# A change to a kernel

A Trainium2 kernel in Tile for eight cores. Each change is traced through the code before it is run; then its result is given, and at the end why.

## The kernel

This version passes the check below. Parts that the changes do not touch are left out, as marked.

~~~python
import concourse.bass as bass
import concourse.tile as tile
from concourse import mybir
from concourse.masks import make_identity
from contextlib import ExitStack
from concourse.libnrt import PhysicalAddress, get_dma_mask_from_physical, logical_to_physical_core_id
F32 = mybir.dt.float32
BF = mybir.dt.bfloat16
I32 = mybir.dt.int32
U32 = mybir.dt.uint32
ACT = mybir.ActivationFunctionType
ALU = mybir.AluOpType
AX = mybir.AxisListType
GROUPS = [4, 4, 4, 2, 1, 1]
def input_shard_spec():
    return {
        "x": (("core_a", "core_b"), None, None),
        "ctx_512": (("core_a", "core_b"), None, None),
    }
def kernel(tc, ins, outs):
    nc = tc.nc
    x = ins["x"]
    ctx = ins["ctx_512"]
    out = outs[0]
    V = nc.vector
    S = nc.scalar
    T = nc.tensor
    with ExitStack() as es:
        cpool = es.enter_context(tc.sbuf_pool(name="const", bufs=1))
        wpool = es.enter_context(tc.sbuf_pool(name="wts", bufs=1))
        ppool = es.enter_context(tc.sbuf_pool(name="persist", bufs=1))
        psA = es.enter_context(tc.psum_pool(name="psA", bufs=1))
        acc = [psA.tile([128, 512], F32, name=f"acc{t}") for t in range(2)]
        U = [psA.tile([128, 2, 256], F32, name=f"U{c}") for c in range(3)]
        M = [psA.tile([128, 512], F32, name=f"M{k}") for k in range(3)]
        gbanks = [u[:].rearrange("p a b -> p (a b)") for u in U] + [m[:] for m in M]
        gcount = [0]
        def gbank():
            gcount[0] += 1
            return gbanks[(gcount[0] - 1) % 6]
        ges = ExitStack()
        gpool = ges.enter_context(tc.sbuf_pool(name="gat", bufs=1))
        tpool = ges.enter_context(tc.sbuf_pool(name="tmp", bufs=2))
        xt = gpool.tile([128, 4, 512], BF, name="xt")
        for t in range(4):
            nc.scalar.dma_start(out=xt[:, t, :], in_=x[0, t * 128:(t + 1) * 128, :])
        ctxn = gpool.tile([128, 4, 128], BF, name="ctxn")
        nc.sync.dma_start(out=ctxn[:], in_=ctx[0].rearrange("(c p) f -> p c f", p=128))
        w0 = gpool.tile([128, 8, 64], BF, name="w0")
        nc.sync.dma_start(out=w0[:], in_=ins["L0_xattn_W0"].rearrange("h f o -> f h o"))
        bb = gpool.tile([1, 2, 512], BF, name="bb")
        nc.sync.dma_start(out=bb[:, 0], in_=ins["L0_xattn_b0"].rearrange("h o -> (h o)").unsqueeze(0))
        nc.sync.dma_start(out=bb[:, 1], in_=ins["L0_xattn_b1"].rearrange("h o -> (h o)").unsqueeze(0))
        gwn = gpool.tile([16, 512], BF, name="gwn")
# ... lines 55 to 60 stand in the diff
        nc.sync.dma_start(out=xo[:], in_=x[0, bass.ds(offs, 256), :].rearrange("(t p) d -> p t d", p=128))
        offpe = (nc.tensor.partition_id() % 2) * 256
        su = wpool.tile([128, 4, 1408], BF, name="su")
        sd = wpool.tile([128, 6, 512], BF, name="sd")
        nc.sync.dma_start_transpose(out=su[:], in_=ins["L0_ffn_shared_up_w"][:, :])
        for i in range(2):
            nc.sync.dma_start_transpose(out=sd[:, 3 * i:3 * i + 2, :], in_=ins["L0_ffn_shared_down_w"][:, 352 * i:352 * i + 256])
            nc.sync.dma_start_transpose(out=sd[:, 3 * i + 2:3 * i + 3, :], in_=ins["L0_ffn_shared_down_w"][:, 352 * i + 224:352 * i + 352])
        eus, eds, where = [], [], []
        uw, dw = ins["L0_ffn_expert_up_w"], ins["L0_ffn_expert_down_w"]
        def load_group(pool, gi):
            e0 = sum(GROUPS[:gi])
            k = GROUPS[gi]
            eu = pool.tile([128, 4, k * 704], BF, name=f"eu{gi}")
            ed = pool.tile([128, 3, k * 512], BF, name=f"ed{gi}")
            nc.sync.dma_start_transpose(out=eu[:], in_=uw[e0:e0 + k].rearrange("e h d -> (e h) d"))
            dv = dw[e0:e0 + k].rearrange("e d h -> (e d) h")
            nc.sync.dma_start_transpose(out=ed[:, 0:2, :], in_=dv[:, 0:256])
            nc.sync.dma_start_transpose(out=ed[:, 2:3, :], in_=dv[:, 224:352])
            eus.append(eu)
            eds.append(ed)
            where.extend((gi, j) for j in range(k))
        for gi in range(3):
            load_group(wpool, gi)
        zz = cpool.tile([128, 512], BF, name="zz")
        nc.gpsimd.memset(zz[:], 0.0)
        ident = cpool.tile([128, 128], BF, name="ident")
# ... lines 88 to 93 stand in the diff
        nc.gpsimd.affine_select(out=triu[:], in_=ones[:], pattern=[[1, 128]], compare_op=ALU.is_gt,
                                fill=0.0, base=0, channel_multiplier=-1)
        iota1 = cpool.tile([128, 256], BF, name="iota1")
        nc.gpsimd.iota(iota1[:], [[1, 256]], base=1, channel_multiplier=0, allow_small_or_imprecise_dtypes=True)
        iota16 = cpool.tile([128, 16], F32, name="iota16")
        nc.gpsimd.iota(iota16[:], [[1, 16]], base=0, channel_multiplier=0, allow_small_or_imprecise_dtypes=True)
        m32 = cpool.tile([128, 1], F32, name="m32")
        nc.gpsimd.memset(m32[:], 1.0)
        nc.gpsimd.memset(m32[0:32], 0.0)
        low = cpool.tile([128, 4, 4], F32, name="low")
        nc.gpsimd.memset(low[:], 1.0)
        nc.gpsimd.affine_select(out=low[:], in_=low[:], pattern=[[1, 4], [-1, 4]], compare_op=ALU.is_gt,
                                fill=0.0, base=0, channel_multiplier=0)
        y = ppool.tile([128, 2, 512], F32, name="y")
        xn = ppool.tile([128, 2, 512], BF, name="xn")
        xnT = ppool.tile([128, 4, 256], BF, name="xnT")
        posm = ppool.tile([128, 2, 16], F32, name="posm")
        cw = ppool.tile([128, 2, 16], F32, name="cw")
        ci = ppool.tile([1, 2, 16], I32, name="ci")
        sgu = [ppool.tile([128, 3, 2, 256], BF, name=f"sgu{k}") for k in range(2)]
        xgs = [ppool.tile([128, 4, 256], BF, name=f"xg{k}") for k in range(2)]
        Ps = [ppool.tile([128, 2, 256], BF, name=f"P{k}") for k in range(2)]
        yys = [ppool.tile([128, 2, 512], BF, name=f"yy{k}") for k in range(2)]
        for k in range(2):
            nc.gpsimd.memset(sgu[k][:], 0.0)
            nc.gpsimd.memset(xgs[k][:], 0.0)
            nc.gpsimd.memset(Ps[k][:], 0.0)
            nc.gpsimd.memset(yys[k][:, 1], 0.0)
        oh = gpool.tile([128, 4, 512], BF, name="oh")
        ohT = gpool.tile([128, 4, 512], BF, name="ohT")
        zT = gpool.tile([128, 512], BF, name="zT")
        h = gpool.tile([128, 4, 4, 128], BF, name="h")
        gT = gpool.tile([128, 4, 256], BF, name="gT")
# ... lines 127 to 132 stand in the diff
        def elu_act(ps):
            r = tpool.tile([128, 512], F32, name="elu_r")
            S.activation(out=r[:], in_=ps, func=ACT.Relu, scale=-1.0)
            S.activation(out=r[:], in_=r[:], func=ACT.Exp, scale=-1.0)
            return r
        ms_ = tc.manual_schedule(engines={mybir.EngineType.PE, mybir.EngineType.Activation, mybir.EngineType.DVE, mybir.EngineType.Pool})
        es.enter_context(ms_)
        dgs, zps, hps, rel = {}, {}, {}, {}
# ... lines 141 to 146 stand in the diff
            rc = tpool.tile([128, 1], F32, name="rc")
            V.reciprocal(rc[:], cnt[:])
            dg = tpool.tile([128, 128], BF, name="dg")
            V.tensor_scalar(out=dg[:], in0=ident[:], scalar1=rc[:], scalar2=None, op0=ALU.mult)
            dgs[t] = dg
        def stB(t):
            b = gbank()
            for c in range(4):
                T.matmul(b[:, c * 128:(c + 1) * 128], lhsT=oh[:, t, c * 128:(c + 1) * 128], rhs=dgs[t][:], start=True, stop=True)
            S.copy(ohT[:, :, t * 128:(t + 1) * 128], b.rearrange("p (a b) -> p a b", a=4))
        def stC(t):
            b = gbank()
            for c in range(4):
                T.matmul(b[:, 0:128], lhsT=ctxn[:, c, :], rhs=ohT[:, c, t * 128:(t + 1) * 128], start=(c == 0), stop=(c == 3))
            V.tensor_copy(zT[:, t * 128:(t + 1) * 128], b[:, 0:128])
        def stD(t):
            b = gbank()
            T.matmul(b, lhsT=ones[0:1, :], rhs=bb[:, 0], start=True, stop=False)
            T.matmul(b, lhsT=zT[:, t * 128:(t + 1) * 128], rhs=w0[:].rearrange("p h o -> p (h o)"), start=False, stop=True)
            rel[t] = (elu_act(b), b)
        def stE(t):
# ... lines 168 to 173 stand in the diff
        stA(1)
        warm(1)
        stC(0)
        stB(1)
        stD(0)
        stA(2)
        stC(1)
        stB(2)
        stD(1)
        stE(0)
        stA(3)
        stC(2)
        stB(3)
        stD(2)
        stE(1)
        stC(3)
        b = gbank()
        for c in range(4):
            T.matmul(b[:, c * 16:(c + 1) * 16], lhsT=gwn[:, c * 128:(c + 1) * 128], rhs=ident[:16, :16], start=True, stop=True)
        stD(3)
# ... lines 194 to 207 stand in the diff
        for f in range(2):
            (S.copy if f else V.tensor_copy)(gT[:, 2 * f:2 * f + 2, :].rearrange("p a b -> p (a b)"), gp[f])
        b = gbank()
        for c in range(4):
            T.matmul(b[:, 0:16], lhsT=ones[:], rhs=gwb[:, c, :], start=(c == 0), stop=(c == 3))
        S.copy(csb[:], b[:, 0:16])
        warm(2)
        mv = tpool.tile([128, 2, 2], F32, name="mv")
        ve = tpool.tile([128, 2], F32, name="ve")
        rs = tpool.tile([128, 2], F32, name="rs")
        sh = tpool.tile([128, 2], I32, name="sh")
        q = tpool.tile([128, 2], F32, name="q")
        u = tpool.tile([128, 2, 2], F32, name="u")
        nmean = tpool.tile([128, 2], F32, name="nmean")
        nb = tpool.tile([128, 2], F32, name="nb")
        v = tpool.tile([128, 2, 16], F32, name="v")
        raws = []
        yTs = []
        def l1a(t):
            for f in range(4):
                T.matmul(ops_[t].rearrange("q (h o) -> q h o", o=64), lhsT=gT[:, f, t * 128:(t + 1) * 128], rhs=w1[:, :, f, :], start=False, stop=(f == 3))
            r = elu_act(ops_[t])
            e1 = tpool.tile([128, 512], F32, name="e1")
            V.scalar_tensor_tensor(out=e1[:], in0=r[:], scalar=-1.0, in1=ops_[t], op0=ALU.add, op1=ALU.max)
            V.tensor_tensor(out=y[:, t, :], in0=e1[:], in1=xo[:, t, :], op=ALU.add)
            st = tpool.tile([128, 6], F32, name="st")
            V.bn_stats(out=st[:], in_=y[:, t, :])
            V.bn_aggr(out=mv[:, t], in_=st[:])
        def l1b(t):
            yp = gbank()
            for c in range(4):
                T.transpose(yp[:, c * 128:(c + 1) * 128], y[:, t, c * 128:(c + 1) * 128], identf[:])
            yT = tpool.tile([128, 4, 128], F32, name="yT")
            S.copy(yT[:].rearrange("p a b -> p (a b)"), yp)
            yTs.append(yT)
        def l1c(t):
            raw = gbank()[:, 0:16]
            for c in range(4):
                T.matmul(raw, lhsT=yTs[t][:, c, :], rhs=gw[:, c, :], start=(c == 0), stop=(c == 3))
# ... lines 247 to 340 stand in the diff
            load_group(wpool2, gi)
        fp = es.enter_context(tc.sbuf_pool(name="ffn", bufs=2))
        mi = [0]
        def bank():
            mi[0] += 1
            return M[mi[0] % 3]
        OC = [0, 128, 224]
        def glu(c, a, par, rA=None):
            sg, uc = sgu[par][:, c, 0, :], sgu[par][:, c, 1, :]
            fa = (lambda ap: ap.shape_from_register(rA)) if rA is not None else (lambda ap: ap)
            S.activation(out=fa(sg), in_=fa(U[c][:, 0, :]), func=ACT.Silu)
            if c == 2:
                S.activation(out=fa(uc), in_=fa(U[c][:, 1, :]), func=ACT.Copy, scale=m32[:])
            else:
                S.activation(out=fa(uc), in_=fa(U[c][:, 1, :]), func=ACT.Copy)
            V.tensor_tensor(out=a[:, c], in0=sg, in1=uc, op=ALU.mult)
        def sup(i):
            a = fp.tile([128, 3, 256], BF, name="a")
            for c in range(3):
                for gu in range(2):
                    r0 = 352 * i + OC[c] + 704 * gu
                    for d in range(4):
                        T.matmul(U[c][:, gu, :], lhsT=su[:, d, r0:r0 + 128], rhs=xnT[:, d, :], start=(d == 0), stop=(d == 3))
                glu(c, a, i)
            return a
        def sdown(i, a):
            for t in range(2):
                for c in range(3):
                    T.matmul(acc[t][:], lhsT=a[:, c, t * 128:(t + 1) * 128], rhs=sd[:, 3 * i + c, :],
                             start=(i == 0 and c == 0), stop=False, skip_group_check=True)
        def reg(eng, which, e, idx):
            hi = 512 if which else 256
            _, (r,) = nc.values_load_multi_w_load_instructions(
                ci[0:1, which, e:e + 1], engines=[eng.engine], min_val=1, max_val=hi,
                skip_runtime_bounds_check_because="counts of 256 tokens, clamped to at least 1 where they are made")
            sr = eng.shape_register(idx)
            eng.move_shape([sr], [[(1, r)]])
            return sr
        def prep(e):
            n_pe = reg(T, 0, e, 2 * e)
            n_dve = reg(V, 0, e, e)
            P = Ps[e % 2]
            dgw = fp.tile([128, 2, 128], BF, name="dgw")
            for t in range(2):
                nc.gpsimd.tensor_scalar(out=dgw[:, t, :], in0=ident[:], scalar1=cw[:, t, e:e + 1], scalar2=None, op0=ALU.mult)
                V.tensor_scalar(out=P[:, t, :], in0=iota1[:], scalar1=posm[:, t, e:e + 1], scalar2=None, op0=ALU.is_equal)
            return n_pe, n_dve, dgw
        def gather(e, pr):
            n_pe, n_dve, dgw = pr
            xg, P = xgs[e % 2], Ps[e % 2]
            for d2 in range(2):
                b = bank()
                for k in range(2):
                    d = 2 * d2 + k
                    for t in range(2):
                        T.matmul(b[:, k * 256:(k + 1) * 256].shape_from_register(n_pe), lhsT=xn[:, t, d * 128:(d + 1) * 128],
                                 rhs=P[:, t, :].shape_from_register(n_pe), start=(t == 0), stop=(t == 1))
                for k in range(2):
                    V.tensor_copy(xg[:, 2 * d2 + k, :].shape_from_register(n_dve), b[:, k * 256:(k + 1) * 256].shape_from_register(n_dve))
            b = bank()
            for g in range(2):
                for t in range(2):
                    T.matmul(b[:, g * 256 + t * 128:g * 256 + (t + 1) * 128], lhsT=P[:, t, g * 128:(g + 1) * 128], rhs=dgw[:, t, :], start=True, stop=True)
            PT = fp.tile([128, 2, 256], BF, name="PT", bufs=3)
            V.tensor_copy(PT[:].rearrange("p a b -> p (a b)"), b[:])
            return PT
        def eup(e, pr):
            n_pe = pr[0]
            n_act = reg(S, 0, e, 2 * e)
            gi, j = where[e]
            w = eus[gi]
            xg = xgs[e % 2]
            a = fp.tile([128, 3, 256], BF, name="a")
            for c in range(3):
                for gu in range(2):
                    r0 = 704 * j + 352 * gu + OC[c]
                    for d in range(4):
                        T.matmul(U[c][:, gu, :].shape_from_register(n_pe), lhsT=w[:, d, r0:r0 + 128],
                                 rhs=xg[:, d, :].shape_from_register(n_pe), start=(d == 0), stop=(d == 3))
                glu(c, a, e % 2, n_act)
            return a
        def edown(e, a):
            gi, j = where[e]
            w = eds[gi]
            yy = yys[e % 2]
            m_pe = reg(T, 1, e, 2 * e + 1)
            m_act = reg(S, 1, e, 2 * e + 1)
            b1, b2 = bank(), bank()
            for c in range(3):
                T.matmul(b1[:], lhsT=a[:, c, 0:128], rhs=w[:, c, j * 512:(j + 1) * 512], start=(c == 0), stop=(c == 2))
            S.copy(yy[:, 0], b1[:])
            for c in range(3):
                T.matmul(b2[:].shape_from_register(m_pe), lhsT=a[:, c, 128:256],
                         rhs=w[:, c, j * 512:(j + 1) * 512].shape_from_register(m_pe), start=(c == 0), stop=(c == 2))
            S.activation(out=yy[:, 1].shape_from_register(m_act), in_=b2[:].shape_from_register(m_act), func=ACT.Copy)
            return m_pe
        def scat(e, m_pe, PT):
            yy = yys[e % 2]
            for t in range(2):
                T.matmul(acc[t][:], lhsT=PT[:, 0, t * 128:(t + 1) * 128], rhs=yy[:, 0], start=False, stop=False, skip_group_check=True)
                T.matmul(acc[t][:].shape_from_register(m_pe), lhsT=PT[:, 1, t * 128:(t + 1) * 128],
                         rhs=yy[:, 1].shape_from_register(m_pe), start=False, stop=(e == 15), skip_group_check=True)
# ... lines 443 to 450 left out
        for e in range(16):
# ... lines 452 to 454 left out
            if late is not None:
# ... lines 456 to 461 left out
        mine = fp.tile([128, 2, 512], BF, name="mine", bufs=1)
        every = eus[0][:].rearrange("p a b -> p (a b)")[:, 0:8192].rearrange("p (t r d) -> p t r d", t=2, r=8)
        send_to_first(tc, nc, V, every, mine, y, acc, out)
def send_to_first(tc, nc, V, every, mine, y, acc, out):
    ov = out.rearrange("b (h t p) d -> p t (b h) d", h=2, t=2, p=128)
    with tc.collective(replica_groups=[list(range(8))], shared_outs=[every], sems=2) as cc:
        for t in range(2):
            V.tensor_tensor(out=mine[:, t, :], in0=y[:, t, :], in1=acc[t][:], op=ALU.add)
        for arm in tc.SwitchCoreId([mybir.EngineType.Pool], n=256):
            rank = arm.logical % 8
            phys = [logical_to_physical_core_id(arm.logical - rank + r, arm.node_id_4, trn_type="TRN2") for r in range(8)]
            first = PhysicalAddress.from_phys(phys[0])
            masks = [get_dma_mask_from_physical(p, phys[0]) for p in phys]
            for t in range(2):
                cc.remote_dma(every[:, t, rank, :], mine[:, t, :], remote_sem=cc.sems[t], pid=first.pnc, routing_id=first.rid,
                              dma_engine_mask=masks[rank])
            if rank == 0:
# ... lines 479 to 483 left out
~~~

## The check

Each version is built for the chip and then run in the instruction-level simulator with its race detector on. The run must end, and the outputs must be finite and agree with the reference within bounds. A version can fail by a data race, a semaphore race, a deadlock, NaN or inf, wrong values, a read of memory that it has not written, or a refusal by the build. The simulator fills memory that was never written with NaN and refuses most reads of bytes that still belong to an earlier tile. Tile gives a tile its slot at its first write; tiles of one tag take their slots in the order in which the code first writes them, while other ready work may be reordered; a deadlock over slots is found when the kernel is built.

## Change 1, to the kernel above

~~~diff
--- before.py
+++ after.py
@@ -55,6 +55,10 @@
         nc.sync.dma_start(out=gwn[:], in_=ins["L0_ffn_gate_w"][:, :])
         w1 = gpool.tile([128, 8, 4, 64], BF, name="w1")
         nc.sync.dma_start(out=w1[:], in_=ins["L0_xattn_W1"].rearrange("h (p c) o -> p h c o", c=4))
+        av = gpool.tile([8, 2, 2, 64], BF, name="av")
+        for l in range(2):
+            for k, nm in enumerate(("self", "neigh")):
+                nc.scalar.dma_start(out=av[:, l, k, :], in_=ins[f"L0_xattn_a_{nm}{l}"][:, :])
         pid = nc.sync.partition_id()
         offs = (pid % 2) * 256
         xo = ppool.tile([128, 2, 512], BF, name="xo")
@@ -88,6 +92,8 @@
         make_identity(nc, ident[:])
         ones = cpool.tile([128, 128], BF, name="ones")
         nc.gpsimd.memset(ones[:], 1.0)
+        onesf = cpool.tile([1, 128], F32, name="onesf")
+        nc.gpsimd.memset(onesf[:], 1.0)
         identf = cpool.tile([128, 128], F32, name="identf")
         nc.gpsimd.tensor_copy(identf[:], ident[:])
         triu = cpool.tile([128, 128], BF, name="triu")
@@ -127,6 +133,12 @@
         gw = gpool.tile([128, 4, 16], F32, name="gw")
         gwb = gpool.tile([128, 4, 16], BF, name="gwb")
         csb = gpool.tile([128, 16], F32, name="csb")
+        junk = gpool.tile([128, 512], BF, name="junk")
+        xm4 = gpool.tile([128, 4], F32, name="xm4")
+        xs2 = gpool.tile([128, 4], F32, name="xs2")
+        ssq = gpool.tile([128, 2, 4], F32, name="ssq")
+        viol = gpool.tile([128, 2], F32, name="viol")
+        flag = gpool.tile([1, 1], I32, name="flag")
         def warm(n):
             for _ in range(n):
                 T.matmul(acc[1][:], lhsT=zz[:, 0:128], rhs=zz[:], start=True, stop=True)
@@ -141,6 +153,7 @@
         def stA(t):
             mx = tpool.tile([128, 8], F32, name="mx")
             V.max(out=mx[:], in_=xt[:, t, :])
+            nc.gpsimd.tensor_copy(xm4[:, t:t + 1], mx[:, 0:1])
             cnt = tpool.tile([128, 1], F32, name="cnt")
             V.tensor_scalar(out=oh[:, t, :], in0=xt[:, t, :], scalar1=mx[:, 0:1], scalar2=0.0,
                             op0=ALU.is_equal, op1=ALU.add, accum_out=cnt[:])
@@ -168,6 +181,8 @@
             r, b = rel[t]
             V.scalar_tensor_tensor(out=h[:, t].rearrange("q c p -> q p c"), in0=r[:].rearrange("q (p c) -> q p c", c=4),
                                    scalar=-1.0, in1=b.rearrange("q (p c) -> q p c", c=4), op0=ALU.add, op1=ALU.max)
+        for t in range(4):
+            S.activation(out=junk[:], in_=xt[:, t, :], func=ACT.Square, accum_out=xs2[:, t:t + 1])
         warm(14)
         stA(0)
         stB(0)
@@ -194,14 +209,73 @@
         stE(2)
         S.copy(gw[:].rearrange("p a b -> p (a b)"), b[:, 0:64])
         S.copy(gwb[:].rearrange("p a b -> p (a b)"), b[:, 0:64])
+        wsq = gpool.tile([128, 8, 4, 64], BF, name="wsq")
+        w0sq = gpool.tile([128, 512], BF, name="w0sq")
+        asq = gpool.tile([8, 2, 128], F32, name="asq")
+        an2 = gpool.tile([8, 2], F32, name="an2")
+        wn2 = gpool.tile([1, 2, 8], F32, name="wn2")
+        kk = gpool.tile([1, 2], F32, name="kk")
+        S.activation(out=wsq[:].rearrange("p h c o -> p (h c o)"), in_=w1[:].rearrange("p h c o -> p (h c o)"), func=ACT.Square)
+        S.activation(out=w0sq[:], in_=w0[:].rearrange("p h o -> p (h o)"), func=ACT.Square)
+        S.activation(out=asq[:].rearrange("p l f -> p (l f)"), in_=av[:].rearrange("p l k o -> p (l k o)"), func=ACT.Square)
+        for c in range(4):
+            S.activation(out=junk[:, 0:128], in_=ctxn[:, c, :], func=ACT.Square, accum_out=ssq[:, 0, c:c + 1])
+        bw = [gbank(), gbank()]
+        def norms():
+            T.matmul(bw[0][0:1, :], lhsT=ones[:, 0:1], rhs=w0sq[:], start=True, stop=True)
+            for c in range(4):
+                T.matmul(bw[1][0:1, :].rearrange("p (h o) -> p h o", o=64), lhsT=ones[:, 0:1], rhs=wsq[:, :, c, :], start=(c == 0), stop=(c == 3))
+            for l in range(2):
+                V.tensor_reduce(out=wn2[:, l], in_=bw[l][0:1, :].rearrange("p (h o) -> p h o", o=64), axis=AX.X, op=ALU.add)
+            V.tensor_reduce(out=an2[:], in_=asq[:], axis=AX.X, op=ALU.add)
+        def check():
+            b = gbank()
+            for l in range(2):
+                T.matmul(b[0:1, 8 * l:8 * l + 8], lhsT=an2[:, l:l + 1], rhs=identf[0:8, 0:8], start=True, stop=True)
+            V.tensor_tensor(out=wn2[:].rearrange("p l h -> p (l h)"), in0=wn2[:].rearrange("p l h -> p (l h)"), in1=b[0:1, 0:16], op=ALU.mult)
+            V.tensor_reduce(out=kk[:], in_=wn2[:], axis=AX.X, op=ALU.max)
+            T.matmul(b[:, 16:18], lhsT=onesf[:], rhs=kk[:], start=True, stop=True)
+            bnd = tpool.tile([128, 2, 4], F32, name="bnd")
+            V.tensor_tensor(out=bnd[:], in0=ssq[:], in1=b[:, 16:18].unsqueeze(2).to_broadcast([128, 2, 4]), op=ALU.mult)
+            V.tensor_reduce(out=viol[:, 1:2], in_=bnd[:].rearrange("p l t -> p (l t)"), axis=AX.X, op=ALU.max)
+            V.tensor_scalar(out=viol[:, 1:2], in0=viol[:, 1:2], scalar1=117000.0, scalar2=None, op0=ALU.is_gt)
+            V.tensor_tensor(out=cl[:], in0=cl[:], in1=cr[:], op=ALU.is_lt)
+            V.tensor_reduce(out=viol[:, 0:1], in_=cl[:].rearrange("p k t -> p (k t)"), axis=AX.X, op=ALU.add)
+            V.tensor_tensor(out=viol[:, 1:2], in0=viol[:, 1:2], in1=viol[:, 0:1], op=ALU.add)
+            T.matmul(b[0:1, 32:33], lhsT=viol[:, 1:2], rhs=onesc[:], start=True, stop=True)
+            V.tensor_scalar(out=flag[:], in0=b[0:1, 32:33], scalar1=0.0, scalar2=None, op0=ALU.add)
+        onesc = gpool.tile([128, 1], F32, name="onesc")
+        G = nc.gpsimd
+        G.memset(onesc[:], 1.0)
+        p1 = gpool.tile([128, 4], F32, name="p1")
+        p2 = gpool.tile([128, 4], F32, name="p2")
+        cl = gpool.tile([128, 2, 4], F32, name="cl")
+        cr = gpool.tile([128, 2, 4], F32, name="cr")
+        half_ = gpool.tile([128, 4, 256], F32, name="half_")
+        G.tensor_tensor(out=half_[:], in0=xt[:, :, 0:256], in1=xt[:, :, 256:512], op=ALU.add)
+        w_ = 128
+        while w_ >= 1:
+            G.tensor_tensor(out=half_[:, :, 0:w_], in0=half_[:, :, 0:w_], in1=half_[:, :, w_:2 * w_], op=ALU.add)
+            w_ //= 2
+        xs1 = half_[:, :, 0]
+        G.tensor_scalar(out=p1[:], in0=xs1, scalar1=1.0 / 512, scalar2=None, op0=ALU.mult)
+        G.tensor_tensor(out=p2[:], in0=xm4[:], in1=p1[:], op=ALU.subtract)
+        G.tensor_tensor(out=p1[:], in0=p1[:], in1=p1[:], op=ALU.mult)
+        G.tensor_scalar(out=xs2[:], in0=xs2[:], scalar1=1.0001 / 512, scalar2=None, op0=ALU.mult)
+        G.tensor_tensor(out=p1[:], in0=xs2[:], in1=p1[:], op=ALU.subtract)
+        G.tensor_scalar(out=cr[:, 0], in0=p1[:], scalar1=3.7, scalar2=3.7e-5, op0=ALU.mult, op1=ALU.add)
+        G.tensor_tensor(out=cl[:, 0], in0=p2[:], in1=p2[:], op=ALU.mult)
+        G.tensor_tensor(out=cl[:, 1], in0=xm4[:], in1=xm4[:], op=ALU.mult)
+        G.tensor_scalar(out=cr[:, 1], in0=cl[:, 0], scalar1=2.0 ** -14, scalar2=None, op0=ALU.mult)
         gp = [gbank(), gbank()]
         ops_ = [gbank(), gbank()]
         for t in range(2):
             T.matmul(ops_[t], lhsT=ones[0:1, :], rhs=bb[:, 1], start=True, stop=False)
         for c in range(4):
             if c == 3:
-                warm(2)
                 stE(3)
+                norms()
+            S.activation(out=junk[:].rearrange("q (c p) -> q c p", c=4), in_=h[:, c], func=ACT.Square, accum_out=ssq[:, 1, c:c + 1])
             for f in range(4):
                 T.matmul(gp[f // 2][:, (f % 2) * 256:(f % 2 + 1) * 256], lhsT=h[:, c, f, :], rhs=ohT[:, c, bass.ds(offpe, 256)],
                          start=(c == 0 and f % 2 == 0), stop=(c == 3), skip_group_check=True)
@@ -247,94 +321,195 @@
             raws.append(raw)
         l1a(0)
         l1a(1)
-        warm(4)
+        check()
+        warm(3)
         l1b(0)
         warm(6)
         l1b(1)
         l1c(0)
         warm(3)
         l1c(1)
-        V.tensor_scalar(out=nmean[:], in0=mv[:, :, 0], scalar1=-1.0, scalar2=None, op0=ALU.mult)
-        V.tensor_scalar(out=ve[:], in0=mv[:, :, 1], scalar1=1e-5, scalar2=None, op0=ALU.add)
-        V.tensor_scalar(out=sh[:], in0=ve[:].bitcast(I32), scalar1=1, scalar2=None, op0=ALU.logical_shift_right)
-        V.tensor_scalar(out=rs[:].bitcast(I32), in0=sh[:], scalar1=-1.0, scalar2=float(0x5f3759df), op0=ALU.mult, op1=ALU.add)
-        V.tensor_tensor(out=q[:], in0=rs[:], in1=rs[:], op=ALU.mult)
-        V.tensor_tensor(out=q[:], in0=q[:], in1=ve[:], op=ALU.mult)
-        V.scalar_tensor_tensor(out=u[:, :, 0], in0=q[:], scalar=3.0, in1=rs[:], op0=ALU.subtract, op1=ALU.mult)
-        V.tensor_tensor(out=q[:], in0=u[:, :, 0], in1=u[:, :, 0], op=ALU.mult)
-        V.tensor_tensor(out=q[:], in0=q[:], in1=ve[:], op=ALU.mult)
-        V.scalar_tensor_tensor(out=u[:, :, 1], in0=q[:], scalar=12.0, in1=u[:, :, 0], op0=ALU.subtract, op1=ALU.mult)
-        V.tensor_scalar(out=rs[:], in0=u[:, :, 1], scalar1=0.0625, scalar2=None, op0=ALU.mult)
-        V.tensor_tensor(out=nb[:], in0=nmean[:], in1=rs[:], op=ALU.mult)
-        for t in range(2):
-            V.scalar_tensor_tensor(out=v[:, t], in0=csb[:], scalar=nmean[:, t:t + 1], in1=raws[t], op0=ALU.mult, op1=ALU.add)
-        S.activation(out=xn[:, 0, :], in_=y[:, 0, :], func=ACT.Identity, scale=rs[:, 0:1], bias=nb[:, 0:1])
-        V.tensor_scalar(out=xn[:, 1, :], in0=y[:, 1, :], scalar1=rs[:, 1:2], scalar2=nb[:, 1:2], op0=ALU.mult, op1=ALU.add)
-        warm(3)
-        for t in range(2):
-            b = gbank()
-            for c in range(4):
-                T.matmul(b[:, c * 128:(c + 1) * 128], lhsT=xn[:, t, c * 128:(c + 1) * 128], rhs=ident[:], start=True, stop=True)
-            S.copy(xnT[:, :, t * 128:(t + 1) * 128], b.rearrange("p (a b) -> p a b", a=4))
-        gs = tpool.tile([128, 2, 4], F32, name="gs")
-        V.tensor_reduce(out=gs[:], in_=v[:].rearrange("p t (g k) -> p t g k", g=4), axis=AX.X, op=ALU.max)
-        ga = gs[:].unsqueeze(2).to_broadcast([128, 2, 4, 4])
-        gb = gs[:].unsqueeze(3).to_broadcast([128, 2, 4, 4])
-        g1 = tpool.tile([128, 2, 4, 4], F32, name="g1")
-        g2 = tpool.tile([128, 2, 4, 4], F32, name="g2")
-        vm = tpool.tile([128, 2], F32, name="vm")
-        nm = tpool.tile([128, 2], F32, name="nm")
-        V.tensor_tensor(out=g2[:], in0=ga, in1=gb, op=ALU.is_ge)
-        V.tensor_tensor(out=g1[:], in0=ga, in1=gb, op=ALU.is_gt)
-        V.tensor_reduce(out=vm[:], in_=gs[:], axis=AX.X, op=ALU.max)
-        V.tensor_tensor(out=g2[:], in0=g2[:], in1=low[:].unsqueeze(1).to_broadcast([128, 2, 4, 4]), op=ALU.mult)
-        V.scalar_tensor_tensor(out=nm[:], in0=vm[:], scalar=-1.0, in1=rs[:], op0=ALU.mult, op1=ALU.mult)
-        V.tensor_tensor(out=g1[:], in0=g1[:], in1=g2[:], op=ALU.max)
-        rank = tpool.tile([128, 8], F32, name="rank")
-        V.tensor_reduce(out=rank[:], in_=g1[:].rearrange("p t g k -> p (t g) k"), axis=AX.X, op=ALU.add)
-        V.tensor_scalar(out=rank[:], in0=rank[:], scalar1=2.0, scalar2=-1e30, op0=ALU.is_ge, op1=ALU.mult)
-        ms = tpool.tile([128, 2, 16], F32, name="ms")
-        V.tensor_tensor(out=ms[:].rearrange("p t (g k) -> p (t g) k", g=4), in0=rank[:].unsqueeze(2).to_broadcast([128, 8, 4]),
-                        in1=v[:].rearrange("p t (g k) -> p (t g) k", g=4), op=ALU.add)
-        em = tpool.tile([128, 2, 8], F32, name="em")
-        ei = tpool.tile([128, 2, 8], U32, name="ei")
-        for t in range(2):
-            V.max(out=em[:, t], in_=ms[:, t])
-        for t in range(2):
-            V.max_index(out=ei[:, t], in_max=em[:, t], in_values=ms[:, t])
-        eif = tpool.tile([128, 2, 4], F32, name="eif")
-        V.tensor_copy(eif[:], ei[:, :, 0:4])
-        ohe = tpool.tile([128, 2, 4, 16], F32, name="ohe")
-        V.tensor_tensor(out=ohe[:].rearrange("p t k e -> p (t k) e"), in0=iota16[:].unsqueeze(1).to_broadcast([128, 8, 16]),
-                        in1=eif[:].rearrange("p t k -> p (t k)").unsqueeze(2).to_broadcast([128, 8, 16]), op=ALU.is_equal)
-        mask = tpool.tile([128, 2, 16], BF, name="mask")
-        with nc.allow_low_precision("0/1 values"):
-            V.tensor_reduce(out=mask[:], in_=ohe[:].rearrange("p t k e -> p t e k"), axis=AX.X, op=ALU.add)
-        s = tpool.tile([128, 2, 16], F32, name="s")
-        Z = tpool.tile([128, 2], F32, name="Z")
-        for t in range(2):
-            S.activation(out=s[:, t], in_=v[:, t], func=ACT.Exp, scale=rs[:, t:t + 1], bias=nm[:, t:t + 1], accum_out=Z[:, t:t + 1])
-        pos = M[2][:, 0:32].rearrange("p (t e) -> p t e", t=2)
-        ncp = M[1][0:1, 0:16]
-        def slots():
-            T.matmul(pos[:, 0, :], lhsT=triu[:], rhs=mask[:, 0], start=True, stop=True)
-            T.matmul(pos[:, 1, :], lhsT=ones[:], rhs=mask[:, 0], start=True, stop=False)
-            T.matmul(pos[:, 1, :], lhsT=triu[:], rhs=mask[:, 1], start=False, stop=True)
-            for t in range(2):
-                T.matmul(ncp, lhsT=ones[:, 0:1], rhs=mask[:, t], start=(t == 0), stop=(t == 1))
-            V.scalar_tensor_tensor(out=posm[:], in0=pos, scalar=1.0, in1=mask[:], op0=ALU.add, op1=ALU.mult)
-            c2 = tpool.tile([1, 16], F32, name="c2")
-            V.tensor_scalar(out=ci[:, 0], in0=ncp, scalar1=1.0, scalar2=None, op0=ALU.max)
-            V.tensor_scalar(out=c2[:], in0=ncp, scalar1=128.0, scalar2=511.0, op0=ALU.is_gt, op1=ALU.mult)
-            V.tensor_scalar(out=ci[:, 1], in0=c2[:], scalar1=1.0, scalar2=None, op0=ALU.add)
-            wsum = tpool.tile([128, 2], F32, name="wsum")
-            V.tensor_tensor(out=cw[:], in0=s[:], in1=mask[:], op=ALU.mult)
-            V.tensor_reduce(out=wsum[:], in_=cw[:], axis=AX.X, op=ALU.add)
-            V.scalar_tensor_tensor(out=wsum[:], in0=Z[:], scalar=1e-20, in1=wsum[:], op0=ALU.mult, op1=ALU.add)
-            V.reciprocal(wsum[:], wsum[:])
-            V.tensor_tensor(out=cw[:], in0=cw[:], in1=wsum[:].unsqueeze(2).to_broadcast([128, 2, 16]), op=ALU.mult)
-        warm(8)
-        slots()
+        def post(raws):
+            V.tensor_scalar(out=nmean[:], in0=mv[:, :, 0], scalar1=-1.0, scalar2=None, op0=ALU.mult)
+            V.tensor_scalar(out=ve[:], in0=mv[:, :, 1], scalar1=1e-5, scalar2=None, op0=ALU.add)
+            V.tensor_scalar(out=sh[:], in0=ve[:].bitcast(I32), scalar1=1, scalar2=None, op0=ALU.logical_shift_right)
+            V.tensor_scalar(out=rs[:].bitcast(I32), in0=sh[:], scalar1=-1.0, scalar2=float(0x5f3759df), op0=ALU.mult, op1=ALU.add)
+            V.tensor_tensor(out=q[:], in0=rs[:], in1=rs[:], op=ALU.mult)
+            V.tensor_tensor(out=q[:], in0=q[:], in1=ve[:], op=ALU.mult)
+            V.scalar_tensor_tensor(out=u[:, :, 0], in0=q[:], scalar=3.0, in1=rs[:], op0=ALU.subtract, op1=ALU.mult)
+            V.tensor_tensor(out=q[:], in0=u[:, :, 0], in1=u[:, :, 0], op=ALU.mult)
+            V.tensor_tensor(out=q[:], in0=q[:], in1=ve[:], op=ALU.mult)
+            V.scalar_tensor_tensor(out=u[:, :, 1], in0=q[:], scalar=12.0, in1=u[:, :, 0], op0=ALU.subtract, op1=ALU.mult)
+            V.tensor_scalar(out=rs[:], in0=u[:, :, 1], scalar1=0.0625, scalar2=None, op0=ALU.mult)
+            V.tensor_tensor(out=nb[:], in0=nmean[:], in1=rs[:], op=ALU.mult)
+            for t in range(2):
+                V.scalar_tensor_tensor(out=v[:, t], in0=csb[:], scalar=nmean[:, t:t + 1], in1=raws[t], op0=ALU.mult, op1=ALU.add)
+            S.activation(out=xn[:, 0, :], in_=y[:, 0, :], func=ACT.Identity, scale=rs[:, 0:1], bias=nb[:, 0:1])
+            V.tensor_scalar(out=xn[:, 1, :], in0=y[:, 1, :], scalar1=rs[:, 1:2], scalar2=nb[:, 1:2], op0=ALU.mult, op1=ALU.add)
+            warm(3)
+            for t in range(2):
+                b = gbank()
+                for c in range(4):
+                    T.matmul(b[:, c * 128:(c + 1) * 128], lhsT=xn[:, t, c * 128:(c + 1) * 128], rhs=ident[:], start=True, stop=True)
+                S.copy(xnT[:, :, t * 128:(t + 1) * 128], b.rearrange("p (a b) -> p a b", a=4))
+            gs = tpool.tile([128, 2, 4], F32, name="gs")
+            V.tensor_reduce(out=gs[:], in_=v[:].rearrange("p t (g k) -> p t g k", g=4), axis=AX.X, op=ALU.max)
+            ga = gs[:].unsqueeze(2).to_broadcast([128, 2, 4, 4])
+            gb = gs[:].unsqueeze(3).to_broadcast([128, 2, 4, 4])
+            g1 = tpool.tile([128, 2, 4, 4], F32, name="g1")
+            g2 = tpool.tile([128, 2, 4, 4], F32, name="g2")
+            vm = tpool.tile([128, 2], F32, name="vm")
+            nm = tpool.tile([128, 2], F32, name="nm")
+            V.tensor_tensor(out=g2[:], in0=ga, in1=gb, op=ALU.is_ge)
+            V.tensor_tensor(out=g1[:], in0=ga, in1=gb, op=ALU.is_gt)
+            V.tensor_reduce(out=vm[:], in_=gs[:], axis=AX.X, op=ALU.max)
+            V.tensor_tensor(out=g2[:], in0=g2[:], in1=low[:].unsqueeze(1).to_broadcast([128, 2, 4, 4]), op=ALU.mult)
+            V.scalar_tensor_tensor(out=nm[:], in0=vm[:], scalar=-1.0, in1=rs[:], op0=ALU.mult, op1=ALU.mult)
+            V.tensor_tensor(out=g1[:], in0=g1[:], in1=g2[:], op=ALU.max)
+            rank = tpool.tile([128, 8], F32, name="rank")
+            V.tensor_reduce(out=rank[:], in_=g1[:].rearrange("p t g k -> p (t g) k"), axis=AX.X, op=ALU.add)
+            V.tensor_scalar(out=rank[:], in0=rank[:], scalar1=2.0, scalar2=-1e30, op0=ALU.is_ge, op1=ALU.mult)
+            ms = tpool.tile([128, 2, 16], F32, name="ms")
+            V.tensor_tensor(out=ms[:].rearrange("p t (g k) -> p (t g) k", g=4), in0=rank[:].unsqueeze(2).to_broadcast([128, 8, 4]),
+                            in1=v[:].rearrange("p t (g k) -> p (t g) k", g=4), op=ALU.add)
+            em = tpool.tile([128, 2, 8], F32, name="em")
+            ei = tpool.tile([128, 2, 8], U32, name="ei")
+            for t in range(2):
+                V.max(out=em[:, t], in_=ms[:, t])
+            for t in range(2):
+                V.max_index(out=ei[:, t], in_max=em[:, t], in_values=ms[:, t])
+            eif = tpool.tile([128, 2, 4], F32, name="eif")
+            V.tensor_copy(eif[:], ei[:, :, 0:4])
+            ohe = tpool.tile([128, 2, 4, 16], F32, name="ohe")
+            V.tensor_tensor(out=ohe[:].rearrange("p t k e -> p (t k) e"), in0=iota16[:].unsqueeze(1).to_broadcast([128, 8, 16]),
+                            in1=eif[:].rearrange("p t k -> p (t k)").unsqueeze(2).to_broadcast([128, 8, 16]), op=ALU.is_equal)
+            mask = tpool.tile([128, 2, 16], BF, name="mask")
+            with nc.allow_low_precision("0/1 values"):
+                V.tensor_reduce(out=mask[:], in_=ohe[:].rearrange("p t k e -> p t e k"), axis=AX.X, op=ALU.add)
+            s = tpool.tile([128, 2, 16], F32, name="s")
+            Z = tpool.tile([128, 2], F32, name="Z")
+            for t in range(2):
+                S.activation(out=s[:, t], in_=v[:, t], func=ACT.Exp, scale=rs[:, t:t + 1], bias=nm[:, t:t + 1], accum_out=Z[:, t:t + 1])
+            pos = M[2][:, 0:32].rearrange("p (t e) -> p t e", t=2)
+            ncp = M[1][0:1, 0:16]
+            def slots():
+                T.matmul(pos[:, 0, :], lhsT=triu[:], rhs=mask[:, 0], start=True, stop=True)
+                T.matmul(pos[:, 1, :], lhsT=ones[:], rhs=mask[:, 0], start=True, stop=False)
+                T.matmul(pos[:, 1, :], lhsT=triu[:], rhs=mask[:, 1], start=False, stop=True)
+                for t in range(2):
+                    T.matmul(ncp, lhsT=ones[:, 0:1], rhs=mask[:, t], start=(t == 0), stop=(t == 1))
+                V.scalar_tensor_tensor(out=posm[:], in0=pos, scalar=1.0, in1=mask[:], op0=ALU.add, op1=ALU.mult)
+                c2 = tpool.tile([1, 16], F32, name="c2")
+                V.tensor_scalar(out=ci[:, 0], in0=ncp, scalar1=1.0, scalar2=None, op0=ALU.max)
+                V.tensor_scalar(out=c2[:], in0=ncp, scalar1=128.0, scalar2=511.0, op0=ALU.is_gt, op1=ALU.mult)
+                V.tensor_scalar(out=ci[:, 1], in0=c2[:], scalar1=1.0, scalar2=None, op0=ALU.add)
+                wsum = tpool.tile([128, 2], F32, name="wsum")
+                V.tensor_tensor(out=cw[:], in0=s[:], in1=mask[:], op=ALU.mult)
+                V.tensor_reduce(out=wsum[:], in_=cw[:], axis=AX.X, op=ALU.add)
+                V.scalar_tensor_tensor(out=wsum[:], in0=Z[:], scalar=1e-20, in1=wsum[:], op0=ALU.mult, op1=ALU.add)
+                V.reciprocal(wsum[:], wsum[:])
+                V.tensor_tensor(out=cw[:], in0=cw[:], in1=wsum[:].unsqueeze(2).to_broadcast([128, 2, 16]), op=ALU.mult)
+            warm(8)
+            slots()
+        post(raws)
+        def slow():
+            with tc.sbuf_pool(name="slow", bufs=1) as sp:
+                eps = sp.tile([128, 1], F32, name="eps")
+                V.memset(eps[:], 1e-5)
+                Mb = sp.tile([128, 512], F32, name="Mb")
+                ee = sp.tile([128, 512], F32, name="ee")
+                e2 = sp.tile([128, 512], F32, name="e2")
+                al = sp.tile([128, 512], BF, name="al")
+                alT = sp.tile([128, 4, 128], BF, name="alT")
+                aB = sp.tile([128, 2, 512], BF, name="aB")
+                at = sp.tile([128, 2, 4, 8], F32, name="at")
+                atT = sp.tile([8, 512], F32, name="atT")
+                row = sp.tile([1, 512], F32, name="row")
+                srow = sp.tile([8, 8, 128], F32, name="srow")
+                V.memset(srow[:], 1.0)
+                nc.gpsimd.affine_select(out=srow[:], in_=srow[:], pattern=[[-1, 8], [0, 128]], compare_op=ALU.is_equal,
+                                        fill=0.0, base=0, channel_multiplier=1)
+                st = sp.tile([128, 6], F32, name="st_s")
+                ms4 = sp.tile([128, 4, 2], F32, name="ms4")
+                small = sp.tile([128, 4], F32, name="small")
+                for t in range(4):
+                    V.bn_stats(out=st[:], in_=xt[:, t, :])
+                    V.bn_aggr(out=ms4[:, t], in_=st[:])
+                S.activation(out=ms4[:, :, 1], in_=ms4[:, :, 1], func=ACT.Sqrt, bias=eps[:])
+                V.reciprocal(ms4[:, :, 1], ms4[:, :, 1])
+                feat, xT = oh, ohT
+                for l in range(2):
+                    for k, nm in enumerate(("self", "neigh")):
+                        nc.gpsimd.dma_start(out=aB[:, k], in_=ins[f"L0_xattn_a_{nm}{l}"].rearrange("h o -> (h o)").unsqueeze(0).to_broadcast([128, 512]))
+                    for mc in range(4):
+                        b = gbank()
+                        if l == 0:
+                            T.matmul(b[:, 0:128], lhsT=ctxn[:, mc, :], rhs=ident[:], start=True, stop=True)
+                            V.tensor_copy(xT[:, 0, mc * 128:(mc + 1) * 128], b[:, 0:128])
+                        else:
+                            for c in range(4):
+                                T.matmul(b[:, c * 128:(c + 1) * 128], lhsT=h[:, mc, c, :], rhs=ident[:], start=True, stop=True)
+                            V.tensor_copy(xT[:, :, mc * 128:(mc + 1) * 128], b.rearrange("p (a b) -> p a b", a=4))
+                    for mc in range(4):
+                        b = gbank()
+                        if l == 0:
+                            T.matmul(b, lhsT=xT[:, 0, mc * 128:(mc + 1) * 128], rhs=w0[:].rearrange("p h o -> p (h o)"), start=True, stop=True)
+                        else:
+                            for c in range(4):
+                                T.matmul(b.rearrange("q (h o) -> q h o", o=64), lhsT=xT[:, c, mc * 128:(mc + 1) * 128], rhs=w1[:, :, c, :], start=(c == 0), stop=(c == 3))
+                        V.tensor_copy(feat[:, mc, :], b)
+                        for k in range(2):
+                            V.tensor_tensor(out=ee[:], in0=b, in1=aB[:, k], op=ALU.mult)
+                            V.tensor_reduce(out=at[:, k, mc, :], in_=ee[:].rearrange("p (h o) -> p h o", o=64), axis=AX.X, op=ALU.add)
+                        b = gbank()
+                        T.transpose(b[0:8, 0:128], at[:, 1, mc, :], identf[:])
+                        V.tensor_copy(atT[:, mc * 128:(mc + 1) * 128], b[0:8, 0:128])
+                    for t in range(4):
+                        V.tensor_scalar(out=Mb[:], in0=xt[:, t, :], scalar1=ms4[:, t, 0:1], scalar2=ms4[:, t, 1:2], op0=ALU.subtract, op1=ALU.mult)
+                        V.tensor_scalar(out=Mb[:], in0=Mb[:], scalar1=-1.0, scalar2=1.0, op0=ALU.mult, op1=ALU.add)
+                        V.tensor_scalar(out=Mb[:], in0=Mb[:], scalar1=-1e10, scalar2=None, op0=ALU.mult)
+                        ob = gbank()
+                        T.matmul(ob, lhsT=ones[0:1, :], rhs=bb[:, l], start=True, stop=False)
+                        for hd in range(8):
+                            nb_ = M[2][:] if ob is not gbanks[5] else M[1][:]
+                            T.matmul(nb_, lhsT=srow[:, hd, :], rhs=atT[:], start=True, stop=True)
+                            V.tensor_scalar(out=ee[:], in0=nb_, scalar1=at[:, 0, t, hd:hd + 1], scalar2=None, op0=ALU.add)
+                            V.scalar_tensor_tensor(out=ee[:], in0=ee[:], scalar=0.2, in1=ee[:], op0=ALU.mult, op1=ALU.max)
+                            V.tensor_tensor(out=ee[:], in0=ee[:], in1=Mb[:], op=ALU.add)
+                            V.tensor_reduce(out=small[:, 0:1], in_=ee[:], axis=AX.X, op=ALU.max)
+                            V.tensor_scalar(out=ee[:], in0=ee[:], scalar1=small[:, 0:1], scalar2=None, op0=ALU.subtract)
+                            S.activation(out=e2[:], in_=ee[:], func=ACT.Exp, accum_out=small[:, 2:3])
+                            V.reciprocal(small[:, 3:4], small[:, 2:3])
+                            V.tensor_scalar(out=al[:], in0=e2[:], scalar1=small[:, 3:4], scalar2=None, op0=ALU.mult)
+                            tb = M[0][:] if ob is not gbanks[3] else U[0][:].rearrange("p a b -> p (a b)")
+                            for c in range(4):
+                                T.matmul(tb[:, c * 128:(c + 1) * 128], lhsT=al[:, c * 128:(c + 1) * 128], rhs=ident[:], start=True, stop=True)
+                            V.tensor_copy(alT[:].rearrange("p a b -> p (a b)"), tb)
+                            for c in range(4):
+                                T.matmul(ob[:, hd * 64:(hd + 1) * 64], lhsT=alT[:, c, :], rhs=feat[:, c, hd * 64:(hd + 1) * 64],
+                                         start=False, stop=(c == 3 and hd == 7), skip_group_check=True)
+                        r = elu_act(ob)
+                        if l == 0:
+                            V.scalar_tensor_tensor(out=h[:, t].rearrange("q c p -> q p c"), in0=r[:].rearrange("q (p c) -> q p c", c=4),
+                                                   scalar=-1.0, in1=ob.rearrange("q (p c) -> q p c", c=4), op0=ALU.add, op1=ALU.max)
+                        else:
+                            V.scalar_tensor_tensor(out=h[:, t].rearrange("q c p -> q (c p)"), in0=r[:], scalar=-1.0, in1=ob, op0=ALU.add, op1=ALU.max)
+                hv = h[:].rearrange("q t c p -> q t (c p)")
+                offv = (nc.vector.partition_id() % 2) * 2
+                raws2 = []
+                for t in range(2):
+                    V.tensor_tensor(out=y[:, t, :].unsqueeze(1), in0=hv[:, bass.ds(offv + t, 1), :], in1=xo[:, t, :].unsqueeze(1), op=ALU.add)
+                    V.bn_stats(out=st[:], in_=y[:, t, :])
+                    V.bn_aggr(out=mv[:, t], in_=st[:])
+                    l1b(t)
+                    raw = gbank()[:, 0:16]
+                    for c in range(4):
+                        T.matmul(raw, lhsT=yTs[-1][:, c, :], rhs=gw[:, c, :], start=(c == 0), stop=(c == 3))
+                    raws2.append(raw)
+                post(raws2)
+        fl = nc.values_load(flag[0:1, 0:1], engines=[mybir.EngineType.PE, mybir.EngineType.Activation, mybir.EngineType.DVE, mybir.EngineType.Pool], min_val=0, max_val=1024)
+        with tc.If(fl > 0):
+            slow()
         ges.close()
         wpool2 = es.enter_context(tc.sbuf_pool(name="wts2", bufs=1, reuse_waits="tile"))
         for gi in range(3, len(GROUPS)):
~~~

### Trace

1. Hunks, in order.
 - `av` [8,2,2,64] BF in `gat`, with four scalar-queue loads.
 - `onesf` [1,128] F32 in `const`.
 - `junk`, `xm4`, `xs2`, `ssq`, `viol`, `flag` in `gat`.
 - `stA`: a Pool copy of the row maximum into `xm4`.
 - Four Square activations into `junk`, with sums into `xs2`.
 - `wsq`, `w0sq`, `asq`, `an2`, `wn2`, `kk`, `onesc`, `p1`, `p2`, `cl`, `cr`, `half_` in `gat`; two banks `bw` taken before `gp` and `ops_`; `norms`, `check`, and a Pool tree sum.
 - Loop over `c`: `warm(2)` gives way to `norms()` after `stE(3)`, plus a Square of `h[:, c]`.
 - `check()` after `l1a(1)`, one warm fewer.
 - Routing wrapped in `post(raws)`; `slow()` with its own pool `slow`; `values_load` of `flag`; `tc.If(fl > 0)`; only then `ges.close()`.

2. Loads and small operands. `av` is written by `nc.scalar.dma_start(out=av[:, l, k, :]` for all four (l,k) pairs, and the Square into `asq` reads all of it. `onesf` and `onesc` are filled by memsets before use. `xm4[:, t:t + 1]` gets columns 0 to 3 from stA(0) to stA(3), all before the Pool arithmetic. Every Pool operand added is in SBUF, which matters because GpSimd has no PSUM access. These close.

3. Tree sum. `half_` first receives 256 columns. With `w_`=128, columns 0:128 += 128:256; a middle trip at 8 adds 8:16 onto 0:8; at 1, column 1 onto column 0. After the last trip `half_[:, :, 0]` is the sum of 512. The output equals one input at each address and does not overlap the other. The steps on one engine are tracked by Tile as read-after-write. No fault.

4. Do the two extra `gbank()` calls shift a bank that is still live? The 13 calls in order give indices:
 - stB(0) 0, stC(0) 1, stB(1) 2, stD(0) 3, stC(1) 4, stB(2) 5
 - stD(1) 0, stC(2) 1, stB(3) 2, stD(2) 3, stC(3) 4, gate weights 5, stD(3) 0

 Before the change `gp` took 1,2 and `ops_` 3,4. Now `bw` takes 1,2, `gp` 3,4, and `ops_` 5 and 0. Bank 0 is `U[0]`, held by `rel[3] = (elu_act(b), b)`.

5. When is bank 0 last read? `stE(3)` runs at `if c == 3:` and reads `in1=b.rearrange(...)`. Earlier in program order stands `T.matmul(ops_[t], lhsT=ones[0:1, :], rhs=bb[:, 1], start=True, stop=False)`; at t=1 it overwrites all 512 columns of bank 0. Tile orders that write behind the Relu read, then `stE(3)` behind the write. So `h[:, 3]` becomes max(exp(min(z,0))-1, b1) in place of the elu of z. Context rows 384 to 511 are wrong, and tokens whose maximum lies there take them through `ohT[:, 3]`. There is no race, since the accesses are ordered.

6. Could the fallback hide that? `slow()` recomputes `h` and `y`, but only for a positive flag. The term `cl < cr` asks whether (max-mean)² falls below about 3.7 times the variance, which a maximum over 512 ordinary draws near 3 sigma does not. The bound 117000 is meant for large norms. The flag is expected to be 0, so the error would stay.

7. Remaining PSUM in `norms` and `check`. `bw` banks 1,2 were read out by stC(2) and stB(3) copies. `csb` then takes index 1, after `norms` has reduced `bw[0]` in program order. `check` takes 2, and the `l1b` and `l1c` calls take 3 and 4, then 5 and 0, the latter after `l1a` read `ops_`. Each VectorE instruction there has at most one PSUM input (`wn2` with `b`, `ssq` with `b`). The groups in `check` all close before the next start. These hold.

8. Does the SBUF fit at the opening of `slow`? `gat` and `tmp` are still open, as `ges.close()` comes after the `If`. Bytes per partition, small tiles padded to 32:
 - `const`: 1024+256+256+512+256+512+64+32+64, plus `onesf` 512 = 3488.
 - `wts`: su 11264, sd 6144, three groups of 22528+12288 = 104448; total 121856.
 - `persist`: xo 2048, y 4096, xn 2048, xnT 2048, posm/cw/ci 384, sgu 6144, xgs 4096, Ps 2048, yys 4096 = 27008.
 - `gat`, old tiles: 13312 (xt, ctxn, w0, bb, gwn, w1) + 8192 (oh, ohT) + 1024 + 4096 + 2048 + 448 = 29120.
 - `gat`, new tiles: av 512, junk 1024, wsq 4096, w0sq 1024, asq 1024, half_ 4096, fourteen small ones 448 = 12224.
 - `tmp`: elu_r, e1, yT 6144, dg 256, ohe 512, others about 1536 = 8448, times 2 bufs = 16896.

 Sum before `slow`: 210592.

9. The limit: the Trainium skill's page on SBUF gives 224 KiB active per partition, about 208 KiB usable after the DMA descriptor scratch, that is 212992 bytes. Step 8 leaves about 2400 bytes.

10. Pool `slow`: Mb, ee, e2 6144; al and alT 2048; aB 2048; at 256; atT 2048; row 2048; srow 4096; eps, st_s, ms4, small 128. Sum 18816, reaching 229408, over 212992 by 16416. `row` is never written, so it may take no slot; without it 227360 is still 14368 over. Counting `tmp` as single-buffered (8448 less) leaves 218912, still above. A tile on one or eight partitions reserves its bytes on all partitions, so `atT`, `srow` and `row` save nothing. Whether the `If` is taken is irrelevant, since its body is traced and placed at build.

11. Could a pool be released earlier? `wts`, `persist` and `const` feed the expert loop; `gat` is read inside `slow` (`xt`, `ctxn`, `w0`, `w1`, `oh`, `ohT`, `h`), and `tmp` by `elu_act` and `post`. Nothing printed closes one before `with tc.sbuf_pool(name="slow", bufs=1) as sp:`. The overflow stands.

12. Fallback body, briefly. `ob` is kept apart from `nb_` and `tb` by the tests against `gbanks[5]` and `gbanks[3]`. `M[1]`, `M[2]` hold `ncp` and `pos`, already consumed by the first `post`. `yTs[-1]` picks the fresh tile.

13. Ranking. Two faults stand: the SBUF sum past the usable space, met while building, and bank 0 overwritten before `stE(3)`, met only in a run. The forecast is a refusal of the build for lack of space; should the allocator have more room than 208 KiB, the overwrite of bank 0 would be met in the run.

Verdict before the run: the build refuses it (chance of passing: 4 in 100).

### Result

The version was refused by the build.

~~~text
ValueError: Not enough space for pool "slow" with 18.375 kb per partition, max_allocated=0 in MemoryType.SB. There was 2.1875 kb per partition left
Pool allocated at kernel.py:473
~~~

## Trying a fix

Steps 8 to 10 found it: the message's 18.375 kb for pool "slow" is exactly step 10's 18816 bytes, `row` included, against 2.1875 kb (2240 bytes) left. The repair must free 16576 bytes. Step 5's early overwrite of bank 0 can be cured by moving `stE(3)`.

~~~diff
--- before.py
+++ after.py
@@ -211,5 +211,5 @@
         S.copy(gwb[:].rearrange("p a b -> p (a b)"), b[:, 0:64])
         wsq = gpool.tile([128, 8, 4, 64], BF, name="wsq")
-        w0sq = gpool.tile([128, 512], BF, name="w0sq")
+        w0sq = zT
         asq = gpool.tile([8, 2, 128], F32, name="asq")
         an2 = gpool.tile([8, 2], F32, name="an2")
@@ -268,4 +268,5 @@
         G.tensor_tensor(out=cl[:, 1], in0=xm4[:], in1=xm4[:], op=ALU.mult)
         G.tensor_scalar(out=cr[:, 1], in0=cl[:, 0], scalar1=2.0 ** -14, scalar2=None, op0=ALU.mult)
+        stE(3)
         gp = [gbank(), gbank()]
         ops_ = [gbank(), gbank()]
@@ -274,5 +275,4 @@
         for c in range(4):
             if c == 3:
-                stE(3)
                 norms()
             S.activation(out=junk[:].rearrange("q (c p) -> q c p", c=4), in_=h[:, c], func=ACT.Square, accum_out=ssq[:, 1, c:c + 1])
@@ -417,14 +417,13 @@
                 eps = sp.tile([128, 1], F32, name="eps")
                 V.memset(eps[:], 1e-5)
-                Mb = sp.tile([128, 512], F32, name="Mb")
-                ee = sp.tile([128, 512], F32, name="ee")
-                e2 = sp.tile([128, 512], F32, name="e2")
-                al = sp.tile([128, 512], BF, name="al")
-                alT = sp.tile([128, 4, 128], BF, name="alT")
-                aB = sp.tile([128, 2, 512], BF, name="aB")
+                Mb = y[:, 0, :]
+                ee = y[:, 1, :]
+                e2 = ee
+                al = wsq[:, 4:6].rearrange("p h c o -> p (h c o)")
+                alT = wsq[:, 6:8].rearrange("p h c o -> p (h c o)").rearrange("p (a b) -> p a b", a=4)
+                aB = wsq[:, 0:4].rearrange("p h c o -> p (h c o)").rearrange("p (k f) -> p k f", k=2)
                 at = sp.tile([128, 2, 4, 8], F32, name="at")
                 atT = sp.tile([8, 512], F32, name="atT")
-                row = sp.tile([1, 512], F32, name="row")
-                srow = sp.tile([8, 8, 128], F32, name="srow")
+                srow = half_[0:8].rearrange("p a (b c) -> p (a b) c", c=128)
                 V.memset(srow[:], 1.0)
                 nc.gpsimd.affine_select(out=srow[:], in_=srow[:], pattern=[[-1, 8], [0, 128]], compare_op=ALU.is_equal,
~~~

Pool `slow` falls to 2432 bytes, and `w0sq` on the dead `zT` raises the free space from 2240 to 3264. `y` is rewritten only after the last use of `Mb` and `ee`; `wsq` and `half_` are finished before the branch. Bank 0 is read before `ops_` takes it. The risk lies in views used as tiles, and in what the space error hid: the `If` body, its DMAs, and left-out lines. Chance of passing: 62 in 100.

The patched version passed the check.

The run confirms that pool `slow` fits and the outputs agree, in simulation only; the patched version was not run on a chip. The patch cures the space fault. Moving `stE(3)` was not tested alone, nor is it shown that the body of the `If` ran. Given up are separate `ee` and `e2` and the place of `stE(3)` at `c == 3`. `aB` could instead lie in `xn`, dead until `post(raws2)`.

## Why change 1 failed

The deciding rule is the message's own: a pool must fit what remains per partition while the earlier pools are open, and a conditional body is allocated at build. Before the change no further pool opened between `tmp` and `ges.close()`.

The second rule is that ordered accesses do not save a bank's data when its next writer overwrites the columns before its last reader in program order. Before the change `gp` and `ops_` took indices 1 to 4, so bank 0 kept its data until `stE(3)`.

On a chip. The build refuses this version, so no program exists and nothing reaches a chip.

The trace in hindsight. The forecast was right. Steps 8 to 11 decided it.

Step 8, "fourteen small ones 448": thirteen tiles, the 448 bytes being right. Step 9, "leaves about 2400 bytes": the message gives 2240; the 160 between them are not explained by printed lines. Step 10, "over 212992 by 16416": the shortfall was 16576. Step 10, "it may take no slot": the 18.375 kb includes `row`.

Step 6 guessed at inputs that are not printed, and its outcome was not run.

The second fault, `ops_[1]` in bank 0 before `stE(3)`, holds by the code but was not run. The patched version lacks it: `stE(3)` now stands before `ops_` is taken and written.

To carry over. When a change opens a new pool while earlier pools are still open, add up in bytes every open pool plus the new one, including tiles inside a conditional body. When it adds calls to a rotating bank helper, recount the indices against each bank's last reader.
